# Re-timing the last attention turn and final FFN tail across the engines, and moving the second batch's first norm statistics earlier in the prologue

A Trainium2 kernel in raw Bass, reviewed for correctness before it was run.

## The reference

~~~python
import numpy as np
import jax
import jax.numpy as jnp
def _softmax(x, axis=-1):
    return jax.nn.softmax(x, axis=axis)
def _gelu(x):
    return jax.nn.gelu(x, approximate=True)
def _silu(x):
    return jax.nn.silu(x)
def _sigmoid(x):
    return jax.nn.sigmoid(x)
def _layernorm(x, axis=-1, eps=1e-05):
    m = jnp.mean(x, axis=axis, keepdims=True)
    v = jnp.var(x, axis=axis, keepdims=True)
    return (x - m) / jnp.sqrt(v + eps)
def _scatter_add(tgt, idx, src, axis=0):
    return tgt.at[idx].add(src)
def _segment_sum(src, seg, n):
    return jax.ops.segment_sum(src, seg, n)
kernel_name = 'mk_hybrid_d1_jaxref_r8_8915b7'
def setup_inputs(seed: int=0):
    np.random.seed(seed)
    _w = jnp.asarray
    def _L0_attn_a_setup():
        import jax, jax.numpy as jnp
        import numpy as np
        B, S, D, H = (4, 256, 128, 16)
        key = jax.random.key(seed)
        k1, k2, k3 = jax.random.split(key, 3)
        x = jax.random.normal(k1, (B, S, D), dtype=jnp.float32)
        w1 = jax.random.normal(k2, (D, 3 * D), dtype=jnp.float32) * (1.0 / np.sqrt(D))
        b1 = jnp.zeros((3 * D,), dtype=jnp.float32)
        w2 = jax.random.normal(k3, (D, D), dtype=jnp.float32) * (1.0 / np.sqrt(D))
        b2 = jnp.zeros((D,), dtype=jnp.float32)
        return {'x': x, 'w1': w1, 'b1': b1, 'w2': w2, 'b2': b2}
    _L0_attn_a_in = _L0_attn_a_setup()
    def _L0_attn_b_setup():
        import jax, jax.numpy as jnp
        import numpy as np
        import math
        D_MODEL = 128
        NUM_HEADS = 16
        THETA = 10000.0
        def _rope(x, theta):
            n, d_k = (x.shape[-2], x.shape[-1])
            powers = jnp.arange(0, d_k, 2, dtype=jnp.float32) / d_k
            freqs = 1.0 / theta ** powers
            t = jnp.arange(n, dtype=jnp.float32)
            angles = jnp.outer(t, freqs)
            cos = jnp.cos(angles).astype(x.dtype)
            sin = jnp.sin(angles).astype(x.dtype)
            x_even = x[..., 0::2]
            x_odd = x[..., 1::2]
            rot_even = x_even * cos - x_odd * sin
            rot_odd = x_even * sin + x_odd * cos
            return jnp.stack([rot_even, rot_odd], axis=-1).reshape(x.shape)
        key = jax.random.key(seed)
        ks = jax.random.split(key, 5)
        B, N, D = (2, 256, D_MODEL)
        std = math.sqrt(2.0 / (D + D))
        x = jax.random.normal(ks[0], (B, N, D), dtype=jnp.float32)
        wq = jax.random.normal(ks[1], (D, D), dtype=jnp.float32) * std
        wk = jax.random.normal(ks[2], (D, D), dtype=jnp.float32) * std
        wv = jax.random.normal(ks[3], (D, D), dtype=jnp.float32) * std
        wo = jax.random.normal(ks[4], (D, D), dtype=jnp.float32) * std
        return {'x': x, 'wq': wq, 'wk': wk, 'wv': wv, 'wo': wo}
    _L0_attn_b_in = _L0_attn_b_setup()
    def _L0_ffn_setup():
        import jax, jax.numpy as jnp
        import numpy as np
        DIM = 128
        HIDDEN = 384
        SCALE = 1.0 / 127.0
        def _dequant(w_int, dtype):
            return w_int.astype(dtype) * jnp.asarray(SCALE, dtype)
        key = jax.random.key(seed)
        k_x, k_g, k_u, k_d = jax.random.split(key, 4)
        x = jax.random.normal(k_x, (4, 256, DIM), dtype=jnp.float32)
        w_gate = jax.random.randint(k_g, (HIDDEN, DIM), -127, 128, dtype=jnp.int32)
        w_up = jax.random.randint(k_u, (HIDDEN, DIM), -127, 128, dtype=jnp.int32)
        w_down = jax.random.randint(k_d, (DIM, HIDDEN), -127, 128, dtype=jnp.int32)
        return {'x': x, 'w_gate': w_gate, 'w_up': w_up, 'w_down': w_down}
    _L0_ffn_in = _L0_ffn_setup()
    _d = {'L0_attn_a_x': _L0_attn_a_in['x'], 'L0_attn_a_w1': _L0_attn_a_in['w1'], 'L0_attn_a_b1': _L0_attn_a_in['b1'], 'L0_attn_a_w2': _L0_attn_a_in['w2'], 'L0_attn_a_b2': _L0_attn_a_in['b2'], 'L0_attn_b_wq': _L0_attn_b_in['wq'], 'L0_attn_b_wk': _L0_attn_b_in['wk'], 'L0_attn_b_wv': _L0_attn_b_in['wv'], 'L0_attn_b_wo': _L0_attn_b_in['wo'], 'L0_ffn_w_gate': _L0_ffn_in['w_gate'], 'L0_ffn_w_up': _L0_ffn_in['w_up'], 'L0_ffn_w_down': _L0_ffn_in['w_down']}
    _x0 = _d['L0_attn_a_x']
    _d['L0_attn_a_x'] = jax.random.normal(jax.random.fold_in(jax.random.key(seed), 1), (8, 512, 128), dtype=_x0.dtype)
    del _x0
    return _d
def reference(L0_attn_a_x, L0_attn_a_w1, L0_attn_a_b1, L0_attn_a_w2, L0_attn_a_b2, L0_attn_b_wq, L0_attn_b_wk, L0_attn_b_wv, L0_attn_b_wo, L0_ffn_w_gate, L0_ffn_w_up, L0_ffn_w_down):
    def _L0_attn_a_ref(x, w1, b1, w2, b2):
        import jax, jax.numpy as jnp
        import numpy as np
        B, S, D, H = (4, 256, 128, 16)
        b, s, d = x.shape
        h = H
        dh = d // h
        qkv = jnp.einsum('bsd,de->bse', x, w1) + b1
        q, k, v = jnp.split(qkv, 3, axis=2)
        def sh(t):
            return t.reshape(b, s, h, dh).transpose(0, 2, 1, 3)
        q, k, v = (sh(q), sh(k), sh(v))
        w = jnp.einsum('bhqd,bhkd->bhqk', q, k)
        w = jax.nn.softmax(w, axis=-1)
        a = jnp.einsum('bhqk,bhkd->bhqd', w, v)
        a = a.transpose(0, 2, 1, 3).reshape(b, s, d)
        out = jnp.einsum('bsd,de->bse', a, w2) + b2
        return out
    def _L0_attn_b_ref(x, wq, wk, wv, wo):
        import jax, jax.numpy as jnp
        import numpy as np
        import math
        D_MODEL = 128
        NUM_HEADS = 16
        THETA = 10000.0
        def _rope(x, theta):
            n, d_k = (x.shape[-2], x.shape[-1])
            powers = jnp.arange(0, d_k, 2, dtype=jnp.float32) / d_k
            freqs = 1.0 / theta ** powers
            t = jnp.arange(n, dtype=jnp.float32)
            angles = jnp.outer(t, freqs)
            cos = jnp.cos(angles).astype(x.dtype)
            sin = jnp.sin(angles).astype(x.dtype)
            x_even = x[..., 0::2]
            x_odd = x[..., 1::2]
            rot_even = x_even * cos - x_odd * sin
            rot_odd = x_even * sin + x_odd * cos
            return jnp.stack([rot_even, rot_odd], axis=-1).reshape(x.shape)
        B, N, D = x.shape
        H = NUM_HEADS
        d_k = D // H
        def split_heads(t):
            return t.reshape(B, N, H, d_k).transpose(0, 2, 1, 3)
        Q = split_heads(x @ wq.T)
        K = split_heads(x @ wk.T)
        V = split_heads(x @ wv.T)
        Q = _rope(Q, THETA)
        K = _rope(K, THETA)
        scale = 1.0 / math.sqrt(d_k)
        scores = jnp.einsum('bhqd,bhkd->bhqk', Q, K) * scale
        causal_mask = jnp.triu(jnp.ones((N, N), dtype=bool), k=1)
        scores = jnp.where(causal_mask, -jnp.inf, scores)
        attn = jax.nn.softmax(scores, axis=-1)
        out = jnp.einsum('bhqk,bhkd->bhqd', attn, V)
        out = out.transpose(0, 2, 1, 3).reshape(B, N, D)
        return out @ wo.T
    def _L0_ffn_ref(x, w_gate, w_up, w_down):
        import jax, jax.numpy as jnp
        import numpy as np
        DIM = 128
        HIDDEN = 384
        SCALE = 1.0 / 127.0
        def _dequant(w_int, dtype):
            return w_int.astype(dtype) * jnp.asarray(SCALE, dtype)
        wg = _dequant(w_gate, x.dtype)
        wu = _dequant(w_up, x.dtype)
        wd = _dequant(w_down, x.dtype)
        gate = jnp.einsum('bsd,hd->bsh', x, wg)
        up = jnp.einsum('bsd,hd->bsh', x, wu)
        h = jax.nn.silu(gate) * up
        return jnp.einsum('bsh,dh->bsd', h, wd)
    x = L0_attn_a_x
    x = x + _L0_attn_a_ref(_layernorm(x, axis=-1), L0_attn_a_w1, L0_attn_a_b1, L0_attn_a_w2, L0_attn_a_b2)
    x = x + _L0_ffn_ref(_layernorm(x, axis=-1), L0_ffn_w_gate, L0_ffn_w_up, L0_ffn_w_down)
    x = x + _L0_attn_b_ref(_layernorm(x, axis=-1), L0_attn_b_wq, L0_attn_b_wk, L0_attn_b_wv, L0_attn_b_wo)
    x = x + _L0_ffn_ref(_layernorm(x, axis=-1), L0_ffn_w_gate, L0_ffn_w_up, L0_ffn_w_down)
    return x
_drawn_inputs = setup_inputs
def setup_inputs(seed=0):
    import zlib
    import numpy as np
    out = dict(_drawn_inputs(seed))
    spreads = {'L0_attn_a_b1': (0.0, 0.1), 'L0_attn_a_b2': (0.0, 0.1)}
    factors = {'L0_attn_b_wq': 8.0, 'L0_attn_b_wk': 8.0, 'L0_attn_b_wv': 8.0, 'L0_attn_b_wo': 8.0}
    for name, (base, spread) in spreads.items():
        noise = np.random.default_rng([zlib.crc32(name.encode()), seed]).standard_normal(out[name].shape)
        drawn = base * np.exp(spread * noise) if base else spread * noise
        out[name] = jnp.asarray(drawn.astype(out[name].dtype))
    for name, factor in factors.items():
        out[name] = (out[name] * factor).astype(out[name].dtype)
    return out
~~~

## The kernel before

This version passed the check below.

Parts that the change does not touch are left out, as marked.

~~~python
from contextlib import ExitStack
import numpy as np
import concourse.bass as bass
from concourse import mybir
F32 = mybir.dt.float32
BF16 = mybir.dt.bfloat16
I32 = mybir.dt.int32
ACT = mybir.ActivationFunctionType
ALU = mybir.AluOpType
AX = mybir.AxisListType
NB, T, D, H = 8, 512, 128, 16
DH = D // H
HB = 3
TT = T // 128
G, J = 4, 4
QUADS = G * TT
EPS = 1e-5
WSCALE = 1.0 / 127.0
PARTS = 3
HALF = DH // 2
PROD = 6 * DH
SH = 96
KROWS = SH + PARTS
BIG = -3.0e38
LA, LB = 0, 1
JOBS = 2 * NB
OROW = 32
SUMROW = DH
FRONT_A = {(2, 0): "norm_A", (2, 1): "qk_even_A", (3, 1): "qk_odd_A", (4, 1): "v_A"}
FRONT_B_IN_A = {(6, 0): "norm_B", (6, 1): "qk_even_B", (7, 0): "qk_odd_B", (12, 1): "v_B"}
FRONT_B_IN_B = {(5, 1): "norm_B", (6, 1): "qk_even_B", (7, 1): "qk_odd_B", (8, 0): "v_B"}
SHIFTS = {(1, 0): "shift0", (5, 0): "shift1", (9, 0): "shift2", (13, 0): "shift3"}
TAIL_IN_A = {(5, 1): "out_proj", (7, 1): "norm_mid", (8, 0): "gate0", (9, 1): "up0", (10, 1): "gate1",
             (11, 1): "up1", (13, 1): "gate2", (14, 1): "up2", (15, 1): "down"}
TAIL_IN_B = {(6, 0): "out_proj", (8, 1): "norm_mid", (9, 1): "gate0", (10, 1): "up0", (11, 1): "gate1",
             (12, 1): "up1", (13, 1): "gate2", (14, 1): "up2", (15, 1): "down"}
TAIL_ORDER = ["out_proj", "norm_mid", "gate0", "up0", "gate1", "up1", "gate2", "up2", "down"]
class Turn:
    def __init__(self, layer, t, t0):
        self.layer, self.t, self.t0 = layer, t, t0
        self.job, self.job0 = layer * NB + t, layer * NB + t0
        self.front_a = layer == LA and t0 + 2 < NB
        self.tail = self.job0 > 0
        self.front_b = 2 <= self.job0 < NB + 2
        self.b_a = t + 2
        self.b_b = self.job - 2
        prev = self.job - 1
        self.tail_layer = LA if self.job0 <= NB else LB
        self.tail_b = prev - self.tail_layer * NB
        steps = dict(SHIFTS)
        if self.job0 == JOBS - 1:
            del steps[(13, 0)]
        if self.front_a:
            steps.update(FRONT_A)
        if self.tail:
            steps.update(TAIL_IN_A if layer == LA else TAIL_IN_B)
        if self.front_b:
            steps.update(FRONT_B_IN_A if layer == LA else FRONT_B_IN_B)
        self.steps = steps
        self.order = {name: i for i, (_, name) in enumerate(sorted(steps.items()))}
    def number(self, name):
        base = PROLOGUE_STEPS
        for job in range(self.job0):
            base += len(Turn(job // NB, job % NB, job % NB).order)
        return base + self.order[name] + len(self.order) * (self.t - self.t0)
    def group_after(self, g, ahead):
        if g + ahead < G:
            return self.layer, self.t, g + ahead
        if self.job0 == JOBS - 1:
            return None
        if self.layer == LA and self.t0 == NB - 1:
            return LB, 0, g + ahead - G
        return self.layer, self.t + 1, g + ahead - G
class LastTail:
    job, tail_layer, tail_b = JOBS, LB, NB - 1
    def number(self, name):
        last = Turn(LB, NB - 1, NB - 1)
        return last.number(last_name(last)) + 1 + TAIL_ORDER.index(name)
def last_name(turn):
    return max(turn.order, key=turn.order.get)
PROLOGUE = ["norm_A0", "qk_even_A0", "qk_odd_A0", "v_A0",
            "norm_A1", "qk_even_A1", "qk_odd_A1", "v_A1", "shift_first"]
PROLOGUE_STEPS = len(PROLOGUE)
RECIP_QUAD = {LA: 2, LB: 3}
HIGH_B_QUAD = 11
REST_DMAS = 11
CASTS = 5
TWO_ONES = float(np.array([0x3F803F80], np.uint32).view(np.float32)[0])
LOOP_A = (2, 6)
LOOP_B = (2, 7)
def turns(eng, body):
    for layer, (lo, hi) in ((LA, LOOP_A), (LB, LOOP_B)):
        for t in range(lo):
            body(Turn(layer, t, t))
        with eng.Fori(lo, hi) as t:
            body(Turn(layer, t, lo))
        for t in range(hi, NB):
            body(Turn(layer, t, t))
def not_met(count):
    return not isinstance(count, int) or count > 0
def hybrid_block_kernel(nc, x, w_qkv_a, b_qk_a, b_v_a, w_out_a, b_out_a, w_qkv_b, w_out_b,
                        w_gate, w_up, w_down, ident, mask_s, mask_t, rope_cos, rope_sin, out):
    ctx = ExitStack()
    with ctx:
        def sb(name, shape, dt=F32):
            return ctx.enter_context(nc.sbuf_tensor(name, shape, dt))
        def pb(name, shape):
            return ctx.enter_context(nc.psum_tensor(name, shape, F32))
        def sem(name):
            return ctx.enter_context(nc.semaphore(name))
        parts_dram = [nc.dram_tensor(f"parts_{n}", (NB, 2, PARTS, 2, HALF * H, T), BF16).ap() for n in "ab"]
        recip_dram = nc.dram_tensor("recip", (H, T), F32).ap()
        x_all = sb("x_all", [128, NB, TT, D])
        v_all = sb("v_all", [128, NB, TT, D])
        qr = sb("qr", [128, G, J, T], BF16)
        kr = sb("kr", [128, G, J, T], BF16)
# ... lines 117 to 210 left out
        ROWS_DMAS, O_DMAS, PARTS_DMAS = 6, J, 2
# ... lines 212 to 219 left out
        def _(sp):
# ... lines 221 to 232 left out
            assert len(rest) == REST_DMAS
            sp.dma_start(x_all[:, 1, :, :], x_v[:, 1, :, :]).then_inc(x_second, 16)
            for dst, src in rest:
                sp.dma_start(dst, src).then_inc(loaded["rest"], 16)
# ... lines 237 to 243 left out
            def load_rows(group, number):
                layer, b, g = group
                if not_met(QUADS * (number - G + 1)):
                    sp.wait_ge(st_ready, QUADS * (number - G + 1))
                if g == 0:
                    sp.wait_ge(parts_stored[layer], 16 * PARTS_DMAS * (b + 1))
# ... lines 250 to 263 left out
            def move_o(g, number, job):
# ... lines 265 to 267 left out
                if g == 0:
                    if not_met(job):
                        sp.wait_ge(attn_scaled, job)
                for j in range(J):
                    h = J * g + j
                    src = o_raw[OROW * j:OROW * j + DH, g % 2, :]
                    sp.dma_start(o_cols[DH * h:DH * h + DH, :], src).then_inc(o_moved[g % 2], 16)
            def spread_recips(job):
                sp.wait_ge(recip_done, job + 1)
                sp.dma_start(recip_dram.rearrange("h (c t) -> (h c) t", c=8), recips[:, :]).then_inc(recip_stored, 16)
                sp.wait_ge(recip_stored, 16 * (job + 1))
                src = recip_dram.unsqueeze(1).broadcast_to([H, DH, T])
                sp.dma_start(recip_cols[:, :], src).then_inc(recip_loaded, 16)
            def store_out(b, down):
                sp.wait_ge(step_read, down + 1)
                sp.dma_start(out_v[:, b, :, :], x_all[:, b, :, :]).then_inc(out_stored, 16)
            def body(turn):
                first = G * turn.job
                for g in range(G):
                    group = turn.group_after(g, 3)
                    if group:
                        load_rows(group, first + g + 3)
                    group = turn.group_after(g, 1)
                    if group:
                        load_shift(group[2], turn.number(f"shift{g}"))
                    if turn.job0 or g:
                        move_o((g - 1) % G, first + g - 1, turn.job - (g == 0))
                    if g == 0 and turn.tail:
                        spread_recips(turn.job - 1)
                    if g == 1 and turn.front_a:
                        store_parts(LA, turn.b_a)
                    if g == 3 and turn.front_b:
                        store_parts(LB, turn.b_b)
                if turn.tail and turn.tail_layer == LB:
                    store_out(turn.tail_b, turn.number("down"))
            store_parts(LA, 0)
            for g in range(3):
                if g == 0:
                    sp.wait_ge(q_zeroed, 1)
                    sp.wait_ge(k_filled, 2)
                load_rows((LA, 0, g), g)
                if g == 0:
                    sp.dma_start(x_all[:, 2:NB, :, :].rearrange("p b i d -> p (b i) d"),
                                 x_v[:, 2:NB, :, :].rearrange("p b i d -> p (b i) d")).then_inc(x_others, 16)
            store_parts(LA, 1)
            load_shift(0, PROLOGUE.index("shift_first"))
            turns(sp, body)
            move_o(G - 1, G * JOBS - 1, JOBS - 1)
            spread_recips(JOBS - 1)
            store_out(NB - 1, LastTail().number("down"))
            sp.wait_ge(out_stored, 16 * NB)
        @block.tensor
        def _(pe):
            def step_bank(number):
                if not_met(number):
                    pe.wait_ge(step_read, number)
            def transpose_norm(kind, count, number, bank=ps_step[:, :]):
                step_bank(number)
                pe.wait_ge(ln_done[kind], count)
                for i in range(TT):
                    mm = nc.tensor.transpose(bank[:, 128 * i:128 * i + 128], normed[kind][:, i, :], identf[:, :])
                mm.then_inc(step_written, 1)
            def project_qk(kind, e, number, bank=ps_step[:, :]):
                step_bank(number)
                nc.tensor.matmul(bank, wqkv[kind][:, e, :], normed_t[kind][:, :],
                                 start=True, stop=True).then_inc(step_written, 1)
            def project_v(kind, number):
                step_bank(number)
                for i in range(TT):
                    mm = nc.tensor.matmul(ps_step[:, 128 * i:128 * i + 128],
                                          normed_t[kind][:, 128 * i:128 * i + 128], wqkv[kind][:, 2, :],
                                          start=True, stop=True)
                mm.then_inc(step_written, 1)
            def transpose_max(number_of_group, number):
                step_bank(number)
                pe.wait_ge(shift_split, 4 * (number_of_group + 1))
                nc.tensor.transpose(ps_step_b[:, 0:128], negmax_cols[:, :], identb[:, :]).then_inc(step_written, 1)
            def out_proj(turn, number):
                step_bank(number)
                pe.wait_ge(attn_scaled, turn.job)
                for i in range(TT):
                    mm = nc.tensor.matmul(ps_step[:, 128 * i:128 * i + 128], attn_t[:, 128 * i:128 * i + 128],
                                          wout[turn.tail_layer][:, :], start=True, stop=True)
                mm.then_inc(step_written, 1)
            def project_hidden(w, hb, number, bank=ps_step[:, :]):
# ... lines 353 to 355 left out
            def down_proj(number):
# ... lines 357 to 362 left out
                mm.then_inc(step_written, 1)
            def step(turn, u, half):
                name = turn.steps.get((u, half))
                if name is None:
# ... lines 367 to 436 left out
            def body(turn):
                for u in range(QUADS):
                    g, kb = divmod(u, TT)
                    quad = QUADS * turn.job + u
                    group = turn.group_after(g, 2)
                    if kb == 0:
# ... lines 443 to 446 left out
                    if group:
                        scores(group[0], group[2], kb, 0, ahead, turn.job + (g >= 2))
                    step(turn, u, 0)
                    scores_t(turn.layer, g, kb, 2, J * quad + 2)
                    if group:
                        scores(group[0], group[2], kb, 1, ahead, turn.job + (g >= 2))
                    scores_t(turn.layer, g, kb, 3, J * quad + 3)
                    step(turn, u, 1)
                    if turn.job0 or u:
                        before = (u - 1) % QUADS
                        weigh_values(turn.layer if u else turn.tail_layer, before // TT, before % TT,
                                     quad - 1, G * turn.job + g - (kb == 0))
            pe.wait_ge(cast, 1)
            transpose_norm("A", 1, 0)
            pe.wait_ge(loaded["qkv_a"], 48)
            project_qk("A", 0, 1, even_bank)
            project_qk("A", 1, 1, odd_bank)
            project_v("A", 1)
            transpose_norm("A", 2, 1, norm_1_bank)
            project_qk("A", 0, 5, even_bank)
            project_qk("A", 1, 5, odd_bank)
            project_v("A", 5)
            for g in range(2):
                for qt in range(TT):
                    for pair in range(2):
                        scores(LA, g, qt, pair, g, 0)
                    if g == 1 and qt == 0:
                        transpose_max(0, PROLOGUE.index("shift_first"))
            pe.wait_ge(cast, CASTS)
            pe.wait_ge(loaded["rest"], 16 * REST_DMAS)
            turns(pe, body)
            weigh_values(LB, G - 1, TT - 1, QUADS * JOBS - 1, G * JOBS - 1)
            last = LastTail()
            for name in TAIL_ORDER:
                number = last.number(name)
                if name == "out_proj":
                    out_proj(last, number)
                elif name == "norm_mid":
                    transpose_norm("mid", JOBS, number)
                elif name == "down":
                    down_proj(number)
                elif name.startswith("gate"):
                    project_hidden(wg, int(name[-1]), last.number("gate0"), gate_banks[int(name[-1])])
                else:
                    project_hidden(wu, int(name[-1]), last.number("gate0"), up_banks[int(name[-1])])
        @block.scalar
        def _(act):
            def copy_norm(kind, number, bank=ps_step[:, :]):
                act.wait_ge(step_written, number + 1)
                nc.scalar.copy(normed_t[kind][:, :], bank).then_inc(step_read, 1)
            def high_part_a(e, b, number, bank=ps_step[:, :]):
                act.wait_ge(step_written, number + 1)
                if not_met(16 * PARTS_DMAS * b):
                    act.wait_ge(parts_stored[LA], 16 * PARTS_DMAS * b)
# ... lines 501 to 512 left out
            def high_part_b(b):
                act.wait_ge(rope_done, 2 * (b + 1))
                act.wait_ge(parts_stored[LB], 16 * PARTS_DMAS * b)
                nc.scalar.copy(qk_parts["B"][:, 0, :, :], qk_rot[:, :, :]).then_inc(high_done["B"], 1)
            def copy_shift(number_of_group, number):
# ... lines 518 to 523 left out
            def copy_o(g, job):
                act.wait_ge(pv_done, TT * (G * job + g + 1))
                if not_met(16 * O_DMAS * (2 * job + g // 2)):
                    act.wait_ge(o_moved[g % 2], 16 * O_DMAS * (2 * job + g // 2))
                if not_met(16 * (2 * job + g // 2)):
                    act.wait_ge(sums_moved[g % 2], 16 * (2 * job + g // 2))
                nc.scalar.copy(o_raw[:, g % 2, :], ps_o[:, :]).then_inc(o_copied, 1)
            def exp(layer, kb, j, quad):
# ... lines 532 to 537 left out
                nc.scalar.activation(probs[:, kb % 2, j, q0:T], ps_t[j % 2][:, q0:T], ACT.Exp,
                                     scale=1.0 if layer == LA else float(DH) ** -0.5).then_inc(exp_done, 1)
            def step(turn, u, half):
                name = turn.steps.get((u, half))
                if name is not None:
# ... lines 543 to 561 left out
            def body(turn):
                for u in range(QUADS):
                    g, kb = divmod(u, TT)
                    quad = QUADS * turn.job + u
                    exp(turn.layer, kb, 0, quad)
                    exp(turn.layer, kb, 1, quad)
                    if kb == 1 and (turn.job0 or g):
                        copy_o((g - 1) % G, turn.job - (g == 0))
                    step(turn, u, 0)
                    exp(turn.layer, kb, 2, quad)
                    exp(turn.layer, kb, 3, quad)
                    if u == 4 and turn.front_a:
                        mid_part("A", turn.b_a, turn.number("qk_odd_A"))
                    if u == HIGH_B_QUAD and turn.front_b:
                        high_part_b(turn.b_b)
                    if u == HIGH_B_QUAD + 2 and turn.front_b:
                        mid_part("B", turn.b_b)
                    step(turn, u, 1)
            act.wait_ge(half_filled, 1)
            nc.scalar.activation(exp_of_half[:, :], minus_half[:, :], ACT.Exp)
            act.wait_ge(loaded["qkv_a"], 48)
            copy_norm("A", 0)
            high_part_a(0, 0, 1, even_bank)
            high_part_a(1, 0, 2, odd_bank)
            mid_part("A", 0, 2)
            copy_norm("A", 4, norm_1_bank)
            high_part_a(0, 1, 5, even_bank)
            high_part_a(1, 1, 6, odd_bank)
            mid_part("A", 1, 6)
            copy_shift(0, PROLOGUE.index("shift_first"))
            turns(act, body)
            copy_o(G - 1, JOBS - 1)
            last = LastTail()
            copy_norm("mid", last.number("norm_mid"))
            for hb in range(HB):
                if hb:
                    act.wait_ge(step_read, last.number(f"gate{hb - 1}") + 1)
                tanh(JOBS - 1, hb, last.number(f"gate{hb}"), gate_banks[hb])
        @block.vector
        def _(dve):
            def norm_stats(kind, b, count):
                norm_stats_1(kind, b)
                norm_stats_2(kind, count)
            def norm_stats_1(kind, b):
                for i in range(TT):
                    op = nc.vector.bn_stats(stats[kind][:, i, :], x_all[:, b, i, :])
                op.then_inc(ln_stats[kind], 1)
            def norm_stats_2(kind, count):
                dve.wait_ge(ln_stats[kind], count)
                nc.vector.memset(wait_here[:, 0:1], 0.0)
                for i in range(TT):
                    op = nc.vector.bn_aggr(meanvar[kind][:, i, :], stats[kind][:, i, :])
                op.then_inc(ln_aggr[kind], 1)
                dve.wait_ge(ln_aggr[kind], count)
                nc.vector.tensor_scalar_add(var_eps[kind][:, :], meanvar[kind][:, :, 1], EPS).then_inc(ln_eps[kind], 1)
            def finish_norm(kind, b, rstd_count):
                dve.wait_ge(ln_rstd[kind], rstd_count)
                for i in range(TT):
                    op = nc.vector.tensor_scalar(normed[kind][:, i, :], x_all[:, b, i, :],
                                                 meanvar[kind][:, i, 0:1], rstd[kind][:, i, :],
                                                 op0=ALU.subtract, op1=ALU.mult)
                op.then_inc(ln_done[kind], 1)
            def rest_part_a(e, b, bank=ps_step[:, :]):
                dve.wait_ge(high_done["A"], 2 * b + e + 1)
                if not_met(b):
                    dve.wait_ge(low_done["A"], b)
                nc.vector.scalar_tensor_tensor(out=qk_rest["A"][:, e, :], in0=bank, scalar=bqk[:, e:e + 1],
                                               in1=qk_parts["A"][:, 0, e, :], op0=ALU.add,
                                               op1=ALU.subtract).then_inc(step_read, 1)
            def copy_v(layer, b, number):
                dve.wait_ge(step_written, number + 1)
                dst = v_all[:, b, :, :]
                src = ps_step[:, :].rearrange("p (i d) -> p i d", i=TT)
                if layer == LA:
                    op = nc.vector.tensor_tensor(dst, src, bv[:, :].unsqueeze(1).broadcast_to([128, TT, D]), ALU.add)
                else:
                    dve.wait_ge(vaug_copied, G * (b + 1))
                    op = nc.vector.tensor_copy(dst, src)
                op.then_inc(step_read, 1)
            def split_maxima(number_of_group):
                before = 4 * number_of_group
                high, mid, low = (negmax_parts[:, n, :, :] for n in range(PARTS))
                dve.wait_ge(max_done, 2 * TT * (number_of_group + 1))
                nc.vector.tensor_copy(high, negmax[:, :, :]).then_inc(shift_split, 1)
                dve.wait_ge(shift_split, before + 1)
                nc.vector.tensor_tensor(negmax_rest[:, :, :], negmax[:, :, :], high, ALU.subtract).then_inc(shift_split, 1)
                dve.wait_ge(shift_split, before + 2)
                nc.vector.tensor_copy(mid, negmax_rest[:, :, :]).then_inc(shift_split, 1)
                dve.wait_ge(shift_split, before + 3)
                nc.vector.tensor_tensor(low, negmax_rest[:, :, :], mid, ALU.subtract).then_inc(shift_split, 1)
            def residual(b, number):
                dve.wait_ge(step_written, number + 1)
                nc.vector.tensor_tensor(x_all[:, b, :, :], ps_step[:, :].rearrange("p (i d) -> p i d", i=TT),
                                        x_all[:, b, :, :], ALU.add).then_inc(step_read, 1)
                dve.wait_ge(x_first, 16)
                dve.wait_ge(step_read, number + 1)
            def gate(job, hb, bank=ps_step[:, :]):
                count = HB * job + hb + 1
                dve.wait_ge(tanh_done, count)
                nc.vector.scalar_tensor_tensor(out=gate_act[:, :], in0=tanh_g[:, :], scalar=1.0, in1=bank,
                                               op0=ALU.add, op1=ALU.mult).then_inc(step_read, 1)
            def up(hb, number, bank=ps_step[:, :]):
                dve.wait_ge(step_written, number + 1)
                nc.vector.tensor_tensor(hidden[:, hb, :], bank, gate_act[:, :], ALU.mult).then_inc(step_read, 1)
            def reciprocals(job):
                for half in range(2):
                    dve.wait_ge(sums_moved[half], 16 * (G // 2) * (job + 1))
                nc.vector.reciprocal(recips[:, :], sums[:, :]).then_inc(recip_done, 1)
            def maxima(layer, g, i, pair, number):
                qt = query_tile(layer, i)
                keys = last_key(layer, qt)
                dve.wait_ge(s_ready, number + 1)
                nc.vector.tensor_reduce(negmax[:, 2 * pair:2 * pair + 2, qt], ps_s[pair][:, :, 0:keys],
                                        AX.X, ALU.max, negate=True).then_inc(max_done, 1)
            def step(turn, u, half):
                name = turn.steps.get((u, half))
                if name is not None:
# ... lines 679 to 696 left out
            def body(turn):
                for u in range(QUADS):
                    g, kb = divmod(u, TT)
                    group = turn.group_after(g, 2)
                    pairs = 2 * (QUADS * turn.job + u + 2 * TT)
                    if u == 0 and turn.front_a:
                        norm_stats_1("A", turn.b_a)
                    if group:
                        maxima(group[0], group[2], kb, 0, pairs)
                    if turn.tail and turn.layer == LA and u == 6:
                        norm_stats_2("mid", turn.job)
                    step(turn, u, 0)
                    if u == 0 and turn.front_a:
                        norm_stats_2("A", turn.b_a + 1)
                    if turn.front_b and u == 2:
                        norm_stats_1("B", turn.b_b)
                    elif turn.front_b and u == 3:
                        norm_stats_2("B", turn.b_b + 1)
                    if u == RECIP_QUAD[turn.layer] and turn.tail:
                        reciprocals(turn.job - 1)
                    if group:
                        maxima(group[0], group[2], kb, 1, pairs + 1)
                        if kb == TT - 1:
                            split_maxima(G * turn.job + g + 2)
                    if turn.tail and turn.layer == LB and u == 6:
                        norm_stats_2("mid", turn.job)
                    step(turn, u, 1)
            dve.wait_ge(x_first, 16)
            norm_stats("A", 0, 1)
            finish_norm("A", 0, 1)
            nc.vector.memset(negmax_cols[:, :].bitcast(F32), 0.0)
            dve.wait_ge(loaded["ident"], 16)
            nc.vector.tensor_copy(identb[:, :], identf[:, :]).then_inc(cast, 1)
            nc.vector.memset(qr[:, :, :, :].rearrange("p g j t -> p (g j t)").bitcast(F32), 0.0).then_inc(q_zeroed, 1)
            dve.wait_ge(loaded["qkv_a"], 48)
            rest_part_a(0, 0, even_bank)
            rest_part_a(1, 0, odd_bank)
            dve.wait_ge(mid_done["A"], 1)
            nc.vector.tensor_tensor(qk_parts["A"][:, 2, :, :], qk_rest["A"][:, :, :], qk_parts["A"][:, 1, :, :],
                                    ALU.subtract).then_inc(low_done["A"], 1)
            copy_v(LA, 0, 3)
            dve.wait_ge(x_second, 16)
            norm_stats("A", 1, 2)
            dve.wait_ge(loaded["rest"], 16 * REST_DMAS)
            for dst, src, scale in ((wg, w_int[0], WSCALE), (wu, w_int[1], WSCALE), (wd, w_int[2], 0.5 * WSCALE)):
                nc.vector.tensor_scalar(dst[:, :], src[:, :], scale, None, ALU.mult).then_inc(cast, 1)
            nc.vector.tensor_copy(masks_b[:, :, :], masks_f[:, :, :]).then_inc(cast, 1)
            rest_part_a(0, 1, even_bank)
            rest_part_a(1, 1, odd_bank)
            copy_v(LA, 1, 7)
            for g in range(2):
                for qt in range(TT):
                    for pair in range(2):
                        maxima(LA, g, qt, pair, 2 * TT * g + 2 * qt + pair)
                split_maxima(g)
            dve.wait_ge(x_others, 16)
            turns(dve, body)
            reciprocals(JOBS - 1)
            last = LastTail()
            residual(NB - 1, last.number("out_proj"))
            norm_stats("mid", NB - 1, JOBS)
            finish_norm("mid", NB - 1, 2 * (JOBS - 1) + 1)
            for hb in range(HB):
                if hb:
                    dve.wait_ge(step_read, last.number(f"up{hb - 1}") + 1)
                gate(JOBS - 1, hb, gate_banks[hb])
                dve.wait_ge(step_read, last.number(f"gate{hb}") + 1)
                up(hb, last.number(f"up{hb}"), up_banks[hb])
            residual(NB - 1, last.number("down"))
        @block.gpsimd
        def _(pool):
            def inverse_deviation(kind, count):
                pool.wait_ge(ln_eps[kind], count)
                nc.gpsimd.tensor_tensor(rstd[kind][:, :, 0], var_eps[kind][:, :], minus_half[:, :],
                                        ALU.pow).then_inc(ln_rstd[kind], 1)
            def norm_1(kind, b, count):
                inverse_deviation(kind, count)
                mean = meanvar[kind][:, :, 0:1].broadcast_to([128, TT, D])
                nc.gpsimd.tensor_tensor(centred[kind][:, :, :], x_all[:, b, :, :], mean,
                                        ALU.subtract).then_inc(ln_rstd[kind], 1)
            def norm_2(kind, count):
                pool.wait_ge(ln_rstd[kind], 2 * count - (kind == "A"))
                nc.gpsimd.tensor_tensor(normed[kind][:, :, :], centred[kind][:, :, :],
                                        rstd[kind][:, :, :].broadcast_to([128, TT, D]),
                                        ALU.mult).then_inc(ln_done[kind], 1)
            def add_bias(b):
                nc.gpsimd.tensor_tensor(x_all[:, b, :, :], x_all[:, b, :, :],
# ... lines 784 to 795 left out
            def rope_1(b, odd):
                pool.wait_ge(step_read, odd + 1)
                both = [128, 2, T]
                nc.gpsimd.tensor_tensor(by_cos[:, :, :], qk_raw[:, :, :], cosines[:, :].unsqueeze(1).broadcast_to(both),
                                        ALU.mult).then_inc(rope_mul, 1)
                nc.gpsimd.tensor_tensor(by_sin[:, :, :], qk_raw[:, :, :], sines[:, :].unsqueeze(1).broadcast_to(both),
                                        ALU.mult).then_inc(rope_mul, 1)
            def rope_2(b):
                pool.wait_ge(rope_mul, 2 * (b + 1))
# ... lines 805 to 808 left out
            def rest_part_b(b):
                pool.wait_ge(high_done["B"], b + 1)
                nc.gpsimd.tensor_tensor(qk_rest["B"][:, :, :], qk_rot[:, :, :], qk_parts["B"][:, 0, :, :],
                                        ALU.subtract).then_inc(rest_done, 1)
            def scale_attn(job):
                for half in range(2):
                    pool.wait_ge(o_moved[half], 16 * O_DMAS * (G // 2) * (job + 1))
                pool.wait_ge(recip_loaded, 16 * (job + 1))
                nc.gpsimd.tensor_tensor(attn_t[:, :], o_cols[:, :], recip_cols[:, :], ALU.mult).then_inc(attn_scaled, 1)
            def body(turn):
                first = G * turn.job
# ... lines 820 to 824 left out
                for u in range(QUADS):
# ... lines 826 to 829 left out
                    if turn.front_b:
# ... lines 831 to 836 left out
                        elif u == 14:
                            low_part("B", turn.b_b)
                            pool.wait_ge(step_read, turn.number("v_B") + 1)
                    if turn.tail:
                        if u == (5 if late else 3):
                            scale_attn(turn.job - 1)
                        elif u == 6:
                            norm_1("mid", turn.tail_b, turn.job)
                        elif u == 7:
                            norm_2("mid", turn.job)
                    if turn.front_b:
                        if u == (9 if late else 8):
                            rope_1(turn.b_b, turn.number("qk_odd_B"))
                        elif u == (10 if late else 9):
                            rope_2(turn.b_b)
                    if u == 5 and turn.front_a:
                        low_part("A", turn.b_a)
                        pool.wait_ge(step_read, turn.number("v_A") + 1)
            nc.gpsimd.memset(minus_half[:, :], -0.5).then_inc(half_filled, 1)
            pool.wait_ge(half_filled, 1)
            inverse_deviation("A", 1)
            kr_words = kr[:, :, :, :].rearrange("p g j t -> p (g j t)").bitcast(F32)
            nc.gpsimd.memset(kr_words, 0.0).then_inc(k_filled, 1)
            pool.wait_ge(k_filled, 1)
            nc.gpsimd.memset(kr_words[SH:128, :], TWO_ONES).then_inc(k_filled, 1)
            pool.wait_ge(k_filled, 2)
            norm_1("A", 1, 2)
            norm_2("A", 2)
            nc.gpsimd.memset(vaug[:, :, :, :, :], 0.0).then_inc(vaug_filled, 1)
            pool.wait_ge(vaug_filled, 1)
            nc.gpsimd.memset(vaug[:, :, :, :, SUMROW:SUMROW + 1], 1.0).then_inc(vaug_filled, 1)
            pool.wait_ge(vaug_filled, 2)
            pool.wait_ge(step_read, 4)
            for g in range(3):
                copy_values((LA, 0, g), g)
            low_part("A", 1)
            pool.wait_ge(step_read, 8)
            pool.wait_ge(loaded["rest"], 16 * REST_DMAS)
            add_bias(0)
            add_bias(1)
            turns(pool, body)
            scale_attn(JOBS - 1)
            inverse_deviation("mid", JOBS)
_NAMES = ["x", "w_qkv_a", "b_qk_a", "b_v_a", "w_out_a", "b_out_a", "w_qkv_b", "w_out_b",
          "w_gate", "w_up", "w_down", "ident", "mask_s", "mask_t", "rope_cos", "rope_sin"]
def _by_pairs(w):
    return w.reshape(w.shape[0], H, HALF, 2).transpose(0, 3, 2, 1).reshape(w.shape[0], 2, HALF * H)
def _qkv(wq, wk, wv):
    q, k = _by_pairs(wq), _by_pairs(wk)
    return np.ascontiguousarray(np.stack([np.concatenate([q[:, 0], k[:, 0]], 1),
                                          np.concatenate([q[:, 1], k[:, 1]], 1), wv], 1))
def _rope_tables():
    powers = np.arange(0, DH, 2, dtype=np.float32) / np.float32(DH)
    freqs = (np.float32(1.0) / np.float32(10000.0) ** powers).astype(np.float32)
    angles = np.outer(np.arange(T, dtype=np.float32), freqs).T[None, :, None, :]
    rows = np.broadcast_to(angles, (2, HALF, H, T)).reshape(128, T)
    return np.cos(rows).astype(np.float32), np.sin(rows).astype(np.float32)
def kernel(L0_attn_a_x, L0_attn_a_w1, L0_attn_a_b1, L0_attn_a_w2, L0_attn_a_b2, L0_attn_b_wq, L0_attn_b_wk,
           L0_attn_b_wv, L0_attn_b_wo, L0_ffn_w_gate, L0_ffn_w_up, L0_ffn_w_down):
    import concourse.bacc as _bacc
    from concourse.bass_utils import run_bass_kernel_spmd as _run
    w1, b1 = np.asarray(L0_attn_a_w1), np.asarray(L0_attn_a_b1)
    bq, bk = _by_pairs(b1[None, 0:D])[0], _by_pairs(b1[None, D:2 * D])[0]
# ... lines 900 to 919 left out
    for name in _NAMES:
        a = np.ascontiguousarray(arrays[name])
        ins[f"in_{name}"] = a
        args.append(nc.dram_tensor(f"in_{name}", a.shape, mybir.dt.from_np(a.dtype), kind="ExternalInput").ap())
    out = nc.dram_tensor("out_x", (NB, T, D), F32, kind="ExternalOutput").ap()
# ... lines 925 to 928 left out
~~~

## The change

The change shortens both ends of the kernel. In the last turn, the previous batch's FFN tail is spread more thinly, and its `gate2`, `up2` and `down` steps move past the final `weigh_values`, where they fill the wait for the last attention output and its reciprocals. The last attention scaling moves from GpSimd to VectorE, and the store of batch 6 is issued after the last reciprocals have been spread. In the prologue, VectorE takes batch 1's norm statistics while it waits for `mid_done`, so the second norm starts before `copy_v` of batch 0.

~~~diff
--- before.py
+++ after.py
@@ -33,8 +33,10 @@
 TAIL_IN_A = {(5, 1): "out_proj", (7, 1): "norm_mid", (8, 0): "gate0", (9, 1): "up0", (10, 1): "gate1",
              (11, 1): "up1", (13, 1): "gate2", (14, 1): "up2", (15, 1): "down"}
 TAIL_IN_B = {(6, 0): "out_proj", (8, 1): "norm_mid", (9, 1): "gate0", (10, 1): "up0", (11, 1): "gate1",
              (12, 1): "up1", (13, 1): "gate2", (14, 1): "up2", (15, 1): "down"}
+TAIL_IN_LAST = {(6, 0): "out_proj", (8, 1): "norm_mid", (9, 1): "gate0", (11, 0): "up0", (12, 1): "gate1",
+                (14, 0): "up1", (QUADS, 0): "gate2", (QUADS + 1, 0): "up2", (QUADS + 2, 0): "down"}
 TAIL_ORDER = ["out_proj", "norm_mid", "gate0", "up0", "gate1", "up1", "gate2", "up2", "down"]
 class Turn:
     def __init__(self, layer, t, t0):
         self.layer, self.t, self.t0 = layer, t, t0
@@ -51,9 +53,11 @@
         if self.job0 == JOBS - 1:
             del steps[(13, 0)]
         if self.front_a:
             steps.update(FRONT_A)
-        if self.tail:
+        if self.job0 == JOBS - 1:
+            steps.update(TAIL_IN_LAST)
+        elif self.tail:
             steps.update(TAIL_IN_A if layer == LA else TAIL_IN_B)
         if self.front_b:
             steps.update(FRONT_B_IN_A if layer == LA else FRONT_B_IN_B)
         self.steps = steps
@@ -73,12 +77,11 @@
         return self.layer, self.t + 1, g + ahead - G
 class LastTail:
     job, tail_layer, tail_b = JOBS, LB, NB - 1
     def number(self, name):
-        last = Turn(LB, NB - 1, NB - 1)
-        return last.number(last_name(last)) + 1 + TAIL_ORDER.index(name)
-def last_name(turn):
-    return max(turn.order, key=turn.order.get)
+        return last_turn().number("down") + 1 + TAIL_ORDER.index(name)
+def last_turn():
+    return Turn(LB, NB - 1, NB - 1)
 PROLOGUE = ["norm_A0", "qk_even_A0", "qk_odd_A0", "v_A0",
             "norm_A1", "qk_even_A1", "qk_odd_A1", "v_A1", "shift_first"]
 PROLOGUE_STEPS = len(PROLOGUE)
 RECIP_QUAD = {LA: 2, LB: 3}
@@ -297,9 +300,9 @@
                     if g == 1 and turn.front_a:
                         store_parts(LA, turn.b_a)
                     if g == 3 and turn.front_b:
                         store_parts(LB, turn.b_b)
-                if turn.tail and turn.tail_layer == LB:
+                if turn.tail and turn.tail_layer == LB and turn.job0 < JOBS - 1:
                     store_out(turn.tail_b, turn.number("down"))
             store_parts(LA, 0)
             for g in range(3):
                 if g == 0:
@@ -313,8 +316,9 @@
             load_shift(0, PROLOGUE.index("shift_first"))
             turns(sp, body)
             move_o(G - 1, G * JOBS - 1, JOBS - 1)
             spread_recips(JOBS - 1)
+            store_out(NB - 2, last_turn().number("down"))
             store_out(NB - 1, LastTail().number("down"))
             sp.wait_ge(out_stored, 16 * NB)
         @block.tensor
         def _(pe):
@@ -475,8 +479,10 @@
             pe.wait_ge(cast, CASTS)
             pe.wait_ge(loaded["rest"], 16 * REST_DMAS)
             turns(pe, body)
             weigh_values(LB, G - 1, TT - 1, QUADS * JOBS - 1, G * JOBS - 1)
+            for u in range(QUADS, QUADS + 3):
+                step(last_turn(), u, 0)
             last = LastTail()
             for name in TAIL_ORDER:
                 number = last.number(name)
                 if name == "out_proj":
@@ -590,8 +596,9 @@
             mid_part("A", 1, 6)
             copy_shift(0, PROLOGUE.index("shift_first"))
             turns(act, body)
             copy_o(G - 1, JOBS - 1)
+            step(last_turn(), QUADS, 0)
             last = LastTail()
             copy_norm("mid", last.number("norm_mid"))
             for hb in range(HB):
                 if hb:
@@ -730,14 +737,15 @@
             nc.vector.memset(qr[:, :, :, :].rearrange("p g j t -> p (g j t)").bitcast(F32), 0.0).then_inc(q_zeroed, 1)
             dve.wait_ge(loaded["qkv_a"], 48)
             rest_part_a(0, 0, even_bank)
             rest_part_a(1, 0, odd_bank)
+            dve.wait_ge(x_second, 16)
+            norm_stats_1("A", 1)
             dve.wait_ge(mid_done["A"], 1)
             nc.vector.tensor_tensor(qk_parts["A"][:, 2, :, :], qk_rest["A"][:, :, :], qk_parts["A"][:, 1, :, :],
                                     ALU.subtract).then_inc(low_done["A"], 1)
+            norm_stats_2("A", 2)
             copy_v(LA, 0, 3)
-            dve.wait_ge(x_second, 16)
-            norm_stats("A", 1, 2)
             dve.wait_ge(loaded["rest"], 16 * REST_DMAS)
             for dst, src, scale in ((wg, w_int[0], WSCALE), (wu, w_int[1], WSCALE), (wd, w_int[2], 0.5 * WSCALE)):
                 nc.vector.tensor_scalar(dst[:, :], src[:, :], scale, None, ALU.mult).then_inc(cast, 1)
             nc.vector.tensor_copy(masks_b[:, :, :], masks_f[:, :, :]).then_inc(cast, 1)
@@ -750,9 +758,16 @@
                         maxima(LA, g, qt, pair, 2 * TT * g + 2 * qt + pair)
                 split_maxima(g)
             dve.wait_ge(x_others, 16)
             turns(dve, body)
+            step(last_turn(), QUADS, 0)
             reciprocals(JOBS - 1)
+            step(last_turn(), QUADS + 1, 0)
+            step(last_turn(), QUADS + 2, 0)
+            for half in range(2):
+                dve.wait_ge(o_moved[half], 16 * O_DMAS * (G // 2) * JOBS)
+            dve.wait_ge(recip_loaded, 16 * JOBS)
+            nc.vector.tensor_tensor(attn_t[:, :], o_cols[:, :], recip_cols[:, :], ALU.mult).then_inc(attn_scaled, 1)
             last = LastTail()
             residual(NB - 1, last.number("out_proj"))
             norm_stats("mid", NB - 1, JOBS)
             finish_norm("mid", NB - 1, 2 * (JOBS - 1) + 1)
@@ -874,9 +889,8 @@
             pool.wait_ge(loaded["rest"], 16 * REST_DMAS)
             add_bias(0)
             add_bias(1)
             turns(pool, body)
-            scale_attn(JOBS - 1)
             inverse_deviation("mid", JOBS)
 _NAMES = ["x", "w_qkv_a", "b_qk_a", "b_v_a", "w_out_a", "b_out_a", "w_qkv_b", "w_out_b",
           "w_gate", "w_up", "w_down", "ident", "mask_s", "mask_t", "rope_cos", "rope_sin"]
 def _by_pairs(w):
~~~

## The check

The check is the build for the chip, then a run in the instruction-level simulator with its race detector on. The run must end, and the outputs must be finite and agree with the reference within bounds. The ways it can end:

A. it passes
B. a data race: two accesses to the same memory (SBUF, PSUM or DRAM) that nothing orders, a PSUM bank conflict among them
C. a semaphore race: a wait that different increments can meet, or an increment or clear that is not ordered with a wait and can change what the wait sees
D. deadlock or hang: instructions wait on each other for ever, whether the build finds the cycle, the simulator stops, or the run times out
E. NaN or inf turns up in an output or on the way
F. wrong values: finite, but they differ from the reference by more than the check allows
G. a read of memory that was never written or still holds another tile's data, or an access out of bounds
H. the build refuses the kernel: no space, an operand or instruction that the hardware rules do not allow, or a check of the builder such as low-precision accumulation
I. the chip stops the program with an error

## The review, before the run

**Step numbering.** The last turn sorts to shift0, shift1, out_proj, norm_mid, shift2, gate0, up0, gate1, up1, gate2, up2, down. `down` is last, so `LastTail.number` continues correctly. Only this turn has `job0 == JOBS - 1`, because `LOOP_B` ends at 7, so no other base moves.

**Steps after the turns.** PE runs u = 16, 17, 18. ACT runs 16 only, which is the tanh of gate2. DVE runs all three. The order is `weigh_values`, `copy_o`, tanh, gate2, `reciprocals`, up2, down. SP's `spread_recips(15)` needs `recip_done` 16, which DVE gives before up2. DVE's later wait on `recip_loaded` needs only SP work placed before `store_out(NB - 2, ...)`. There is no cycle.

**`attn_scaled`.** GpSimd gives 15 increments and DVE the 16th. SP's `move_o` for job 15 waits for 15 before any of its `o_moved` DMAs, and DVE waits for all of `o_moved` (2048 per half). The 16th is therefore ordered after the 15th and after both waits for 15. The old reader of `attn_t`, the out_proj at (6, 0), is behind DVE's own `residual` wait on `step_written`.

**`rstd["mid"]` and `ln_rstd`.** 15·2 + 1 = 31 matches `2 * (JOBS - 1) + 1`. Dropping `scale_attn` from GpSimd loses no order, because `ln_eps` 16 follows norm_2 of job 15 through PE and DVE.

**Stores.** Batch 6 leaves the body and is issued once afterwards. `out_stored` still reaches 16·8.

**Prologue, buffers.** `stats["A"]` is reused after the `ln_aggr` wait. `meanvar`, `rstd` and `normed["A"]` are rewritten after DVE has seen `high_done`, which follows PE's first transposes and hence `finish_norm`. These are safe.

**Prologue, `step_read`: least trusted.** Five increments matter:
- ACT `copy_norm("A", 0)`
- DVE `rest_part_a(0, 0, even_bank)`
- DVE `rest_part_a(1, 0, odd_bank)`
- DVE `copy_v(LA, 0, 3)`
- ACT `copy_norm("A", 4, norm_1_bank)`

GpSimd runs `pool.wait_ge(step_read, 4)` and then `copy_values((LA, 0, g), g)`, which takes batch 0's values from `v_all`. That wait is meant to stand for `copy_v(LA, 0, 3)`.

Before the change, `norm_stats("A", 1, 2)` stood after `copy_v`. The chain `ln_eps` 2, GpSimd norm, `ln_done` 2, PE transposes, `copy_norm(4)` therefore began behind `copy_v`, and `copy_norm(4)` was always the fifth increment.

Now `norm_stats_2("A", 2)` stands before `copy_v`. What else could hold `copy_norm(4)` back?
- PE's `transpose_norm("A", 2, 1, norm_1_bank)` waits only for `step_read >= 1` and `ln_done["A"] >= 2`. It writes its own bank, so it does not wait for `ps_step` to be read.
- ACT waits for `step_written >= 5`, which comes from PE alone.
- ACT's `mid_part("A", 0, 2)` precedes DVE's `copy_v`, so it cannot wait for it.

Nothing orders `copy_v`'s increment against `copy_norm(4)`'s. With 0, 1, 2 and 4 counted, `step_read` is 4 while batch 0's `v_all` may be unwritten. GpSimd's wait can be met by either the DVE or the ACT increment.

In likely timing `copy_v` comes first: it is DVE's next instruction, while the other path crosses three GpSimd ops, four transposes and an ACT copy. Values would then be right, but a detector that works on ordering should object. The other waits are sound: PE's wait for 5 needs all five increments, and ACT's later wait in `mid_part("A", 1, 6)` follows batch 1's `rest_part_a`, which is behind `copy_v` on DVE.

**Shapes and numerics.** The scaling keeps the same operands and shapes on another engine. No new dtype or layout appears.

A 0.17, B 0.12, C 0.63, D 0.03, E 0.01, F 0.01, G 0.01, H 0.01, I 0.01

Forecast: C

## The result

The version failed with a semaphore race.

~~~text
SemaphoreRace: Pool (I-9813) waits for semaphore $112 step_read >= 4, which can be met by DVE (I-7900) (incremented it to 4) and also by Activation (I-5567) (incremented it to 5): on hardware the wait may pass after either.
~~~

## The repair

A later version passed the same check. Against the failing version:

~~~diff
--- before.py
+++ after.py
@@ -737,20 +737,20 @@
             nc.vector.memset(qr[:, :, :, :].rearrange("p g j t -> p (g j t)").bitcast(F32), 0.0).then_inc(q_zeroed, 1)
             dve.wait_ge(loaded["qkv_a"], 48)
             rest_part_a(0, 0, even_bank)
             rest_part_a(1, 0, odd_bank)
             dve.wait_ge(x_second, 16)
             norm_stats_1("A", 1)
             dve.wait_ge(mid_done["A"], 1)
             nc.vector.tensor_tensor(qk_parts["A"][:, 2, :, :], qk_rest["A"][:, :, :], qk_parts["A"][:, 1, :, :],
                                     ALU.subtract).then_inc(low_done["A"], 1)
+            copy_v(LA, 0, 3)
             norm_stats_2("A", 2)
-            copy_v(LA, 0, 3)
             dve.wait_ge(loaded["rest"], 16 * REST_DMAS)
             for dst, src, scale in ((wg, w_int[0], WSCALE), (wu, w_int[1], WSCALE), (wd, w_int[2], 0.5 * WSCALE)):
                 nc.vector.tensor_scalar(dst[:, :], src[:, :], scale, None, ALU.mult).then_inc(cast, 1)
             nc.vector.tensor_copy(masks_b[:, :, :], masks_f[:, :, :]).then_inc(cast, 1)
             rest_part_a(0, 1, even_bank)
             rest_part_a(1, 1, odd_bank)
             copy_v(LA, 1, 7)
             for g in range(2):
                 for qt in range(TT):
~~~

## Why

**The fault.** `step_read` counts reads of the step banks, and both ACT and DVE increment it. In the prologue the first five increments are:
- ACT `copy_norm("A", 0)`
- DVE `rest_part_a(0, 0, even_bank)`
- DVE `rest_part_a(1, 0, odd_bank)`
- DVE `copy_v(LA, 0, 3)`
- ACT `copy_norm("A", 4, norm_1_bank)`

GpSimd runs `pool.wait_ge(step_read, 4)` before `copy_values((LA, 0, g), g)`, and uses it to mean that `copy_v(LA, 0, 3)` has filled batch 0 of `v_all`. That holds only if `copy_norm` of batch 1 cannot increment before `copy_v`.

Before the change, the order came from DVE's program order. `norm_stats("A", 1, 2)` stood behind `copy_v`. Its last increment, `ln_eps` 2, is what GpSimd's `norm_1("A", 1, 2)` waits for. That leads through `norm_2`, `ln_done` 2 and PE's `transpose_norm("A", 2, 1, norm_1_bank)` to ACT's copy. So the ACT increment could only come after `copy_v`.

The change put `norm_stats_2("A", 2)` ahead of `copy_v(LA, 0, 3)`. The chain to ACT now starts before `copy_v` is issued. PE's transpose asks only for `step_read >= 1` and `ln_done["A"] >= 2`, and it is given `norm_1_bank` instead of `ps_step`, so no wait on `ps_step` brings the order back.

After three increments, the fourth can come from either engine. In the run DVE took the count to 4 and Activation took it to 5. The tool's message names exactly this pair. The first ACT increment cannot be the one it names, because PE's `project_qk` waits for `step_read >= 1`, which puts that increment first.

**The repair.** It swaps two lines, so that `copy_v(LA, 0, 3)` stands before `norm_stats_2("A", 2)`. `ln_eps` 2 is again produced behind `copy_v` on DVE, and the ACT increment is again always the fifth. This cures the fault, because the wait for 4 once more implies that `copy_v` is done. It does not merely quiet the checker.

The early `norm_stats_1("A", 1)` and its `dve.wait_ge(x_second, 16)` stay in front of `mid_done`. The only wait on its `ln_stats` increment in the printed code is DVE's own in `norm_stats_2`, which now stands behind `copy_v`, and the path from DVE to ACT's copy still leaves DVE at `ln_eps`.

**Not involved.** The repair leaves all the tail changes in place: `TAIL_IN_LAST`, the steps after `turns`, the scaling on VectorE and the later `store_out(NB - 2, ...)`. The repaired version passed with them, so none of them breaks the check.

**Not settled.** The failing run stopped at the race. It does not show whether ACT's increment could in practice arrive before `copy_v`'s. In the reported run it did not.

## On a chip

It could do harm: if ACT's increment landed first, GpSimd could copy batch 0's values out of `v_all` before VectorE had written them all, and attention A would then give wrong results without an error. The Trainium skill's big-picture architecture page says that engines run in parallel and synchronise only through semaphores, so nothing on the chip enforces the missing order. In likely timing `copy_v` wins, since it is DVE's next instruction while the other path crosses three GpSimd operations, four transposes and an ACT copy; neither outcome was run on a chip.

## The review in hindsight

The review named the fault and the right letter. The deciding step was to list the five `step_read` increments by engine and then ask "What else could hold `copy_norm(4)` back?" once `ln_eps` 2 no longer stood behind `copy_v`. It checked PE's waits for the second transpose, took `norm_1_bank` to be separate from `ps_step` (its definition is among the lines left out), and concluded that "GpSimd's wait can be met by either the DVE or the ACT increment". The tool's message says the same.

It also kept likely timing apart from order, which is why it chose C over F. The run bears this out, since DVE did reach 4 first.

One weakness is small: the statements about what `mid_part` waits for rest on its place in the call order, because its body is among the lines left out. The verdict needed only that `mid_part("A", 0, 2)` does not wait for `copy_v`, and DVE's `dve.wait_ge(mid_done["A"], 1)` ahead of `copy_v` supports that.

## What to carry to other kernels

When a semaphore is incremented by more than one engine, a wait for a given count is sound only if every increment meant to come after that count is ordered behind all those meant to make it up, the last one included. Such an order can rest on nothing but two statements' places on one engine. So when an instruction moves earlier, follow each semaphore it increments forward to the next increments of any shared counter, and check the waits on that counter again. A run in which the increments arrive in the wanted order does not show that the order is guaranteed.
